# A change to a kernel

A Trainium2 kernel in raw Bass. Each change is traced through the code before it is run; then its result is given, and at the end why.

## The inputs

From the reference program:

~~~python
kernel_name = 'mk_decoder_preln_d2_seqx_r4_4f643d'
~~~

The reference program's inputs, by name, type and shape:

~~~text
x: float32 [4, 512, 256]
ctx_1024: float32 [4, 1601, 256]
L0_attn_norm_weight: float32 [256]
L0_attn_in_proj_w: float32 [1024, 256]
L0_attn_conv_w: float32 [512, 4]
L0_attn_conv_b: float32 [512]
L0_attn_x_proj_w: float32 [48, 512]
L0_attn_dt_proj_w: float32 [512, 16]
L0_attn_dt_proj_b: float32 [512]
L0_attn_A_log: float32 [512, 16]
L0_attn_D: float32 [512]
L0_attn_out_proj_w: float32 [256, 512]
L0_xattn_wq: float32 [256, 1024]
L0_xattn_wk: float32 [256, 1024]
L0_xattn_wv: float32 [256, 1024]
L0_xattn_wo: float32 [1024, 256]
L0_xattn_bo: float32 [256]
L0_xattn_w1: float32 [256, 1024]
L0_xattn_b1: float32 [1024]
L0_xattn_w2: float32 [1024, 256]
L0_xattn_b2: float32 [256]
L0_xattn_ln1_g: float32 [256]
L0_xattn_ln1_b: float32 [256]
L0_xattn_ln2_g: float32 [256]
L0_xattn_ln2_b: float32 [256]
L0_ffn_W_proj: float32 [256, 256]
L0_ffn_b_proj: float32 [256]
L0_ffn_W_gate: float32 [256, 8]
L0_ffn_W1: float32 [8, 256, 1024]
L0_ffn_b1: float32 [8, 1024]
L0_ffn_ln1_g: float32 [8, 1024]
L0_ffn_ln1_b: float32 [8, 1024]
L0_ffn_W2: float32 [8, 1024, 256]
L0_ffn_b2: float32 [8, 256]
L0_ffn_ln_g: float32 [256]
L0_ffn_ln_b: float32 [256]
L1_attn_in_proj_w: float32 [256, 1024]
L1_attn_conv_w: float32 [512, 1, 4]
L1_attn_conv_b: float32 [512]
L1_attn_x_proj_w: float32 [512, 33]
L1_attn_dt_w: float32 [512]
L1_attn_dt_b: float32 [512]
L1_attn_A_log: float32 [512, 16]
L1_attn_D: float32 [512]
L1_attn_out_proj_w: float32 [512, 256]
L1_xattn_Wq: float32 [256, 256]
L1_xattn_bq: float32 [256]
L1_xattn_Wk: float32 [256, 256]
L1_xattn_bk: float32 [256]
L1_xattn_Wv: float32 [256, 256]
L1_xattn_bv: float32 [256]
L1_xattn_Wo: float32 [256, 256]
L1_xattn_bo: float32 [256]
L1_ffn_Wfc_s: float32 [256, 1024]
L1_ffn_bfc_s: float32 [1024]
L1_ffn_Wproj_s: float32 [1024, 256]
L1_ffn_bproj_s: float32 [256]
L1_ffn_Wr: float32 [256, 8]
L1_ffn_Wfc: float32 [8, 256, 1024]
L1_ffn_bfc: float32 [8, 1024]
L1_ffn_Wproj: float32 [8, 1024, 256]
L1_ffn_bproj: float32 [8, 256]
~~~

## The kernel

This version passes the check below. Parts that the changes do not touch are left out, as marked.

~~~python
from contextlib import ExitStack
import numpy as np
import concourse.bass as bass
from concourse import mybir
STAGES = 3
F32 = mybir.dt.float32
U32 = mybir.dt.uint32
ALU = mybir.AluOpType
ACT = mybir.ActivationFunctionType
AX = mybir.AxisListType.X
B, T, D = 4, 512, 256
N = B * T
NT = N // 128
S = 1601
ST = 13
NH = 16
E = 8
HID = 1024
CAP = 512
TRASH = E * CAP
class Flow:
    def __init__(self, sem):
        self.names = ("pe", "act", "dve", "pool", "sp")
        self.q = {e: [] for e in self.names}
        self.new_sem = sem
        self.sem = {e: sem("s_" + e) for e in self.names}
        self.count = {}
        self.waited = {e: {} for e in self.names}
    def wait(self, eng, toks):
        for t in toks:
            if t is None:
                continue
            if isinstance(t, list):
                self.wait(eng, t)
                continue
            key, val = t
            if self.waited[eng].get(key, 0) < val:
                self.waited[eng][key] = val
                self.q[eng].append((None, self.sem[key], val))
    def put(self, eng, fn, toks, inc=True):
        self.wait(eng, toks)
        if not inc:
            self.q[eng].append((fn, None, 0))
            return None
        self.count[eng] = self.count.get(eng, 0) + 1
        self.q[eng].append((fn, self.sem[eng], 1))
        return (eng, self.count[eng])
    def dma(self, eng, key, fn, toks):
        if key not in self.sem:
            self.sem[key] = self.new_sem(key)
        self.wait(eng, toks)
        self.count[key] = self.count.get(key, 0) + 16
        self.q[eng].append((fn, self.sem[key], 16))
        return (key, self.count[key])
    def last(self, *engs):
        return [(e, self.count[e]) for e in engs if self.count.get(e)]
    def fence(self):
        now = self.last(*self.sem)
        for e in self.names:
            self.wait(e, [t for t in now if t[0] != e])
    def play(self, name, eng):
        for fn, sem, val in self.q[name]:
            if fn is None:
                eng.wait_ge(sem, val)
            elif sem is None:
                fn(eng)
            else:
                fn(eng).then_inc(sem, val)
class Ring:
    def __init__(self, aps):
        self.aps = list(aps)
        self.free = [[] for _ in self.aps]
        self.n = 0
    def take(self):
        i = self.n % len(self.aps)
        self.n += 1
        return i, self.aps[i], self.free[i]
    def done(self, i, *toks):
        self.free[i] = list(toks)
def build(nc, d, out):
    with ExitStack() as ctx:
        def sem(name):
            return ctx.enter_context(nc.semaphore(name))
        fl = Flow(sem)
        psum = ctx.enter_context(nc.psum_tensor("psum", [128, 8, 512], F32))
        uid = [0]
        def alloc(c, shape, dt=F32, name="t"):
            uid[0] += 1
            return c.enter_context(nc.sbuf_tensor(f"{name}{uid[0]}", shape, dt))
        def mm(o, lhsT, rhs, start, stop, *w, inc=False):
            return fl.put("pe", lambda e: e.matmul(o, lhsT, rhs, start=start, stop=stop), w, inc)
        def tr(o, i, *w, inc=False):
            n = i.shape[0]
            return fl.put("pe", lambda e: e.transpose(o, i, ident[0:n, 0:n]), w, inc)
        def act(o, i, f, *w, bias=0.0, scale=1.0, accum=None):
            return fl.put("act", lambda e: e.activation(o, i, f, bias=bias, scale=scale, accum_out=accum), w)
        def tt(eng, o, a, b, op, *w):
            return fl.put(eng, lambda e: e.tensor_tensor(o, a, b, op), w)
        def ts(eng, o, a, s1, s2, op0, op1, *w):
            if op1 is None:
                return fl.put(eng, lambda e: e.tensor_scalar(o, a, s1, None, op0), w)
            return fl.put(eng, lambda e: e.tensor_scalar(o, a, s1, s2, op0, op1), w)
        def stt(o, a, s, b, op0, op1, *w):
            return fl.put("dve", lambda e: e.scalar_tensor_tensor(out=o, in0=a, scalar=s, in1=b, op0=op0, op1=op1), w)
        def copy(eng, o, i, *w):
            if eng == "act":
                return fl.put(eng, lambda e: e.copy(o, i), w)
            return fl.put(eng, lambda e: e.tensor_copy(o, i), w)
        def red(o, i, op, *w, negate=False):
            return fl.put("dve", lambda e: e.tensor_reduce(o, i, AX, op, negate=negate), w)
        def rcp(o, i, *w):
            return fl.put("dve", lambda e: e.reciprocal(o, i), w)
        def fill(eng, o, v, *w):
            return fl.put(eng, lambda e: e.memset(o, v), w)
        def load(key, o, i, *w, eng="sp"):
            return fl.dma(eng, key, lambda e: e.dma_start(o, i), w)
        ident = alloc(ctx, [128, 128])[:, :]
        eps = alloc(ctx, [128, 1])[:, :]
        one = alloc(ctx, [128, 1])[:, :]
        c0 = fill("pool", ident, 0.0)
        c1 = fill("pool", eps, 1e-5)
        c1 = fill("pool", one, 1.0)
        c2 = fl.put("pool", lambda e: e.affine_select(out=ident, in_=ident, compare_op=ALU.not_equal, fill=1.0,
                                                      base=0, pattern=[[-1, 128]], channel_multiplier=1), [c0])
        for e in ("pe", "act", "dve"):
            fl.wait(e, [c2, c1])
        X = alloc(ctx, [128, NT, D])
        x_in = []
        for b in range(B):
            x_in.append(load(f"dx{b}", X[:, 4 * b:4 * b + 4, :], d["x"][b].rearrange("(t p) c -> p t c", p=128)))
        PVW = d["pv"].shape[1]
        PV = alloc(ctx, [128, PVW])
        pv_in = load("dpv", PV[:, :], d["pv"])
        for e in ("act", "dve", "pool"):
            fl.wait(e, [pv_in])
        def pv(name, n):
            o = d["pv_at"][name]
            return PV[:, o:o + n]
        def bc_load(c, name, n, key):
            o = d["bc_at"][name]
            t = alloc(c, [128, n], name="bc")
            tok = load(key, t[:, :], d["bc"][:, o:o + n].rearrange("a n -> (a n)").partition_broadcast(128))
            return t, tok
        x_ready = [[t] for t in x_in]
        def ln_stats(c, src, n, waits, wide=1, rows=None, name="st"):
            st = alloc(c, [128, n, 6 * wide], name=name)
            mv = alloc(c, [128, n, 2], name=name)
            sd = alloc(c, [128, n], name=name)
            rs = alloc(c, [128, n], name=name)
            return ln_stats_in(st, mv, sd, rs, src, n, waits, wide, rows)
        def ln_stats_in(st, mv, sd, rs, src, n, waits, wide=1, rows=None):
            toks = []
            pre = []
            if rows and min(rows) < 128:
                pre = [fill("dve", mv[:, :, :], 1.0, *waits)]
            for t in range(n):
                r = rows[t] if rows else 128
                a = src(t)
                w = a.shape[-1] // wide
                for k in range(wide):
                    s = fl.put("dve", lambda e, o=st[0:r, t, 6 * k:6 * k + 6], i=a[:, w * k:w * k + w]:
                               e.bn_stats(o, i), list(waits))
                toks.append((r, s))
            for t in range(n):
                r, s = toks[t]
                m = fl.put("dve", lambda e, o=mv[0:r, t, :], i=st[0:r, t, :]: e.bn_aggr(o, i), [s] + pre)
            q = act(sd[:, :], mv[:, :, 1], ACT.Sqrt, m, bias=eps)
            r = rcp(rs[:, :], sd[:, :], q)
            return mv, sd, rs, r
        def ln_apply(eng, o, i, mv, rs, t, *w, rows=128):
            return ts(eng, o, i, mv[0:rows, t, 0:1], rs[0:rows, t:t + 1], ALU.subtract, ALU.mult, *w)
        DR = {}
        def dram(name, shape):
            DR[name] = nc.dram_tensor(name, shape, F32, kind="Internal").ap()
            return DR[name]
        def mamba(L, R, rms):
            with ExitStack() as c:
                inw = alloc(c, [128, 2, 1024], name="inw")
                xpw = alloc(c, [128, 4, R + 32], name="xpw")
                dtw = alloc(c, [R, 512], name="dtw")
                outw = alloc(c, [128, 4, D], name="outw")
                w_in = load(L + "w", inw[:, :, :], d[L + "inw"])
                w_in = load(L + "w", xpw[:, :, :], d[L + "xpw"])
                w_in = load(L + "w", dtw[:, :], d[L + "dtw"])
                w_in = load(L + "w", outw[:, :, :], d[L + "outw"])
                scr = dram(L + "scr", [B, 32, T])
                xn_r = Ring([alloc(c, [128, D], name="xn")[:, :] for _ in range(4)])
                hT_r = Ring([alloc(c, [128, 2, T], name="hT") for _ in range(1)])
                xs_r = Ring([alloc(c, [128, 4, T + 3], name="xs") for _ in range(1)])
                sz_r = Ring([alloc(c, [128, 4, T], name="sz") for _ in range(2)])
                xc_r = Ring([alloc(c, [128, 4, T], name="xc") for _ in range(2)])
                dt_r = Ring([alloc(c, [128, 4, T], name="dt") for _ in range(2)])
                u_r = Ring([alloc(c, [128, 4, T], name="u") for _ in range(2)])
                tmp_r = Ring([alloc(c, [128, 4, T], name="tmp") for _ in range(1)])
                xd_r = Ring([alloc(c, [R + 32, T], name="xd") for _ in range(2)])
                bc_r = Ring([alloc(c, [128, 2, 4, T], name="bcr") for _ in range(2)])
                a_r = Ring([alloc(c, [128, T], name="a")[:, :] for _ in range(3)])
                bu_r = Ring([alloc(c, [128, T], name="bu")[:, :] for _ in range(4)])
                h_r = Ring([alloc(c, [128, T], name="h")[:, :] for _ in range(3)])
                hc_r = Ring([alloc(c, [128, T], name="hc")[:, :] for _ in range(3)])
                yt = alloc(c, [128, 4, T], name="yt")
                yt_free = []
                A = alloc(c, [128, 64], name="A")
                banks = Ring([psum[:, 4 + i, :] for i in range(4)])
                y_free = [[] for _ in range(4)]
# ... lines 206 to 301 left out
                def step(g):
                    return next(g, None)
# ... lines 304 to 306 left out
                def fetch(b, g):
                    i, bcs, fr = bc_r.take()
                    for j in range(2):
                        tk = load(L + f"bc{i}", bcs[:, j, :, :],
                                  scr[b, 16 * j + 4 * g:16 * j + 4 * g + 4, :].partition_broadcast(128),
                                  sts[b]["bc"], fr)
                    return i, bcs, tk
# ... lines 314 to 368 left out
        def to_features(src, o, banks, waits, ofree, pe_w=()):
            bk = [banks.take() for _ in range(2)]
            for t in range(4):
                for k in range(2):
                    p = tr(bk[k][1][:, 128 * t:128 * t + 128], src(t)[:, 128 * k:128 * k + 128],
                           waits(t), bk[k][2], inc=(t == 3 and k == 1))
            e0 = copy("act", o[:, 0, :], bk[0][1], p, ofree)
            banks.done(bk[0][0], e0)
            e1 = copy("dve", o[:, 1, :], bk[1][1], p, ofree)
            banks.done(bk[1][0], e1)
            return p, [e0, e1]
        def xattn0():
            with ExitStack() as c:
                wq = alloc(c, [128, 2, 1024], name="wq")
                w_q = load("x0wq", wq[:, :, :], d["x0wq"])
                g1, tg = bc_load(c, "x0ln1_g", D, "x0bc")
                b1, tg = bc_load(c, "x0ln1_b", D, "x0bc")
                g2, tg = bc_load(c, "x0ln2_g", D, "x0bc")
                b2, tg = bc_load(c, "x0ln2_b", D, "x0bc")
                bo, tg = bc_load(c, "x0bo", D, "x0bc")
                bb2, tg = bc_load(c, "x0b2", D, "x0bc")
                for e in ("pool", "dve"):
                    fl.wait(e, [tg])
                P = [alloc(c, [128, 8, D], name="P") for _ in range(B)]
# ... lines 393 to 433 left out
                    def ctx_load(b):
                        ib, cx, fc = cx_r.take()
                        tk = load(f"cx{ib}", cx[:, 0:12, :], ctx_d[b, 0:1536, :].rearrange("(t p) c -> p t c", p=128), fc)
                        tk = load(f"cx{ib}", cx[0:rows[12], 12, :], ctx_d[b, 1536:S, :], fc)
                        return ib, cx, tk
# ... lines 439 to 468 left out
                        def g_tile(t, kk):
                            q = rows[t]
                            jk, kn, tkn = kk
                            for f in range(2):
                                for h in range(2):
                                    p = mm(psum[:, 2 * f + h, :], cx[0:q, t, 128 * f:128 * f + 128],
                                           kn[0:q, 512 * h:512 * h + 512], t == 0, t == ST - 1, tkn,
                                           g_free if t == 0 else None, inc=(f == 1 and h == 1))
                            kn_r.done(jk, p)
                            return p
# ... lines 479 to 506 left out
                Q = alloc(c, [128, NT, D], name="Q")
# ... lines 508 to 608 left out
        def ffn0():
            with ExitStack() as c:
# ... lines 611 to 620 left out
                w_p = load("m0w", wg[:, :, :], d["m0wg"])
                bp, tb_ = bc_load(c, "m0bp", D, "m0bc")
                lg_, tb_ = bc_load(c, "m0ln_g", D, "m0bc")
                lb_, tb_ = bc_load(c, "m0ln_b", D, "m0bc")
                for e in ("pool", "dve"):
                    fl.wait(e, [tb_])
                banks = Ring([psum[:, i, :] for i in range(4)])
                mvx, sdx, rsx, r = ln_stats(c, lambda t: X[:, t, :], NT, [q for b in range(B) for q in x_ready[b]])
                XF = alloc(c, [128, NT, D], name="XF")
# ... lines 630 to 727 left out
                def weights(e):
                    i, W1, f1 = W1r.take()
                    j, W2, f2 = W2r.take()
                    k, b1, f3 = b1r.take()
                    l, b2, f4 = b2r.take()
                    tk = load(f"m0e{i}", W1[:, :, :], d["m0W1"][e], f1)
                    tk = load(f"m0e{i}", W2[:, :, :], d["m0W2"][e], f2)
                    o = d["bc_at"]["m0b1"] + HID * e
                    tk = load(f"m0e{i}", b1[:, :], d["bc"][:, o:o + HID].rearrange("a n -> (a n)").partition_broadcast(128), f3)
                    o = d["bc_at"]["m0b2"] + D * e
                    tk = load(f"m0e{i}", b2[:, :], d["bc"][:, o:o + D].rearrange("a n -> (a n)").partition_broadcast(128), f4)
                    return i, W1, W2, b1, b2, tk
                def rows_in(e):
                    i, xe, f = xe_r.take()
                    tk = load(f"m0x{i}", xe[:, :, :], buf[CAP * e:CAP * e + CAP, :].rearrange("(t p) c -> p t c", p=128), f, sc)
                    return i, xe, tk
# ... lines 744 to 747 left out
                    ixe, xe, xtk = nx
                    if e + 1 < E:
                        nw = weights(e + 1)
                        nx = rows_in(e + 1)
                    it, xT, fx = xT_r.take()
                    p, ev = to_features(lambda t: xe[:, t, :], xT, banks, lambda t: xtk, fx)
                    xe_r.done(ixe, p)
                    ihn, hN, fn = hN_r.take()
                    hb = []
                    for t in range(4):
                        i, ps, fr = h_r.take()
                        for h in range(2):
                            for k in range(2):
                                p = mm(ps[:, h, :], xT[:, k, 128 * t:128 * t + 128], W1[:, k, 512 * h:512 * h + 512],
                                       k == 0, k == 1, ev, wtk, fr, inc=(h == 1 and k == 1))
                        v = tt("dve", hN[:, t, :].rearrange("p (a n) -> p a n", a=2), ps,
                               b1[:, :].rearrange("p (a n) -> p a n", a=2), ALU.add, p, fn, wtk)
                        h_r.done(i, v)
                        hb.append(v)
                    xT_r.done(it, p)
                    mv, sd, rs, r = ln_stats_in(*stb, lambda t: hN[:, t, :], 4, hb, 2)
                    nn = [ln_apply("dve", hN[:, t, :], hN[:, t, :], mv, rs, t, r) for t in range(4)]
                    iht, hT, fh = hT_r.take()
                    gs = []
                    for o in range(8):
                        i, bank, fr = banks.take()
                        for t in range(4):
                            p = tr(bank[:, 128 * t:128 * t + 128], hN[:, t, 128 * o:128 * o + 128], nn, fr, inc=(t == 3))
                        g0 = act(hT[:, o, :], bank, ACT.Gelu, p, fh, bias=pv("m0ln1_b", 64)[:, 8 * e + o:8 * e + o + 1],
                                 scale=pv("m0ln1_g", 64)[:, 8 * e + o:8 * e + o + 1])
                        banks.done(i, g0)
                        gs.append(g0)
                    hN_r.done(ihn, p)
                    io, ob, fo = ob_r.take()
                    oo = []
                    for t in range(4):
                        i, bank, fr = banks.take()
                        for o in range(8):
                            p = mm(bank[:, 0:D], hT[:, o, 128 * t:128 * t + 128], W2[:, o, :], o == 0, o == 7, gs[o], fr,
                                   inc=(o == 7))
                        v = tt("dve", ob[:, t, :], bank[:, 0:D], b2[:, :], ALU.add, p, fo)
                        banks.done(i, v)
                        oo.append(v)
                    hT_r.done(iht, p)
                    W1r.done(iw, p)
                    W2r.done(iw, p)
                    b1r.done(iw, v)
                    b2r.done(iw, v)
                    od = load(f"m0o{io}", res[CAP * e:CAP * e + CAP, :].rearrange("(t p) c -> p t c", p=128), ob[:, :, :], oo)
                    ob_r.done(io, od)
                R = alloc(c, [128, NT, D], name="R")
                done = fl.last("m0o0", "m0o1")
                gw = []
                for t in range(NT):
                    gt = fl.dma("pool", f"m0g{t}", lambda e, t=t: e.indirect_dma_start(
                        R[:, t, :], None, res, bass.IndirectOffsetOnAxis(ap=get_i[:, t:t + 1], axis=0)), [q6, zd, done])
                    gw.append(ts("dve", R[:, t, :], R[:, t, :], ws[:, t:t + 1], None, ALU.mult, None, gt, wt))
                mv, sd, rs, r = ln_stats(c, lambda t: R[:, t, :], NT, gw)
                for t in range(NT):
                    v = ln_apply("dve", R[:, t, :], R[:, t, :], mv, rs, t, r)
                    v = tt("pool", R[:, t, :], R[:, t, :], lg_[:, :], ALU.mult, v)
                    v = tt("pool", R[:, t, :], R[:, t, :], lb_[:, :], ALU.add, v)
                    v = tt("pool", X[:, t, :], X[:, t, :], R[:, t, :], ALU.add, v)
                    x_ready[t // 4] = [v]
            fl.fence()
        def xattn1():
            with ExitStack() as c:
                wq = alloc(c, [128, 2, 512], name="wq")
                wk = alloc(c, [128, 2, 512], name="wk")
                wv = alloc(c, [128, 2, D], name="wv")
                wo = alloc(c, [128, 2, D], name="wo")
                for n, t in (("x1wq", wq), ("x1wk", wk), ("x1wv", wv), ("x1wo", wo)):
                    w_in = load("x1w", t[:, :, :], d[n])
                bv, tb_ = bc_load(c, "x1bv", D, "x1bc")
                bo, tb_ = bc_load(c, "x1bo", D, "x1bc")
                for e in ("pool", "dve"):
                    fl.wait(e, [tb_])
                mask = alloc(c, [128, 128], name="mask")
                z = fill("pool", mask[:, :], 0.0)
                mk = fl.put("pool", lambda e: e.affine_select(out=mask[:, :], in_=mask[:, :], compare_op=ALU.is_ge,
                            fill=-1e30, base=0, pattern=[[-1, 128]], channel_multiplier=1), [z])
                banks = Ring([psum[:, i, :] for i in (4, 5)])
                obank = Ring([psum[:, i, :] for i in (6, 7)])
                mv, sd, rs, r = ln_stats(c, lambda t: X[:, t, :], NT, [q for b in range(B) for q in x_ready[b]])
                fn_r = Ring([alloc(c, [128, 4, D], name="fn") for _ in range(1)])
                fT_r = Ring([alloc(c, [128, 2, T], name="fT") for _ in range(1)])
                cT_r = Ring([alloc(c, [128, 2, T], name="cT") for _ in range(2)])
                q_r = Ring([alloc(c, [128, 4, T], name="q") for _ in range(2)])
                k_r = Ring([alloc(c, [128, 4, T], name="k") for _ in range(2)])
                v_r = Ring([alloc(c, [128, 4, D], name="v") for _ in range(2)])
                p_r = Ring([alloc(c, [128, 4, T], name="p") for _ in range(2)])
                pT_r = Ring([alloc(c, [128, T], name="pT")[:, :] for _ in range(4)])
                nm_r = Ring([alloc(c, [128, 4], name="nm")[:, :] for _ in range(4)])
                sm_r = Ring([alloc(c, [128, NH], name="sm")[:, :] for _ in range(2)])
                o_r = Ring([alloc(c, [128, D], name="o")[:, :] for _ in range(2)])
                oT_r = Ring([alloc(c, [128, 2, 128], name="oT") for _ in range(2)])
                s_free = []
                for b in range(B):
                    ic, cT, fc = cT_r.take()
                    ct = load(f"x1c{ic}", cT[:, :, :], d["x1ctxT"][b], fc)
                    i_f, fn, ff = fn_r.take()
                    w = [ln_apply("dve", fn[:, t, :], X[:, 4 * b + t, :], mv, rs, 4 * b + t, r, ff) for t in range(4)]
                    it, fT, ft = fT_r.take()
                    p, ev = to_features(lambda t: fn[:, t, :], fT, banks, lambda t: w[t], ft)
                    fn_r.done(i_f, p)
                    iq, q, fq = q_r.take()
                    ik, k_, fk = k_r.take()
                    iv, v_, fv = v_r.take()
                    qk = []
                    for g in range(4):
                        for dst, src, wgt, bias, eng, fd in ((q, fT, wq, "x1bq", "act", fq), (k_, cT, wk, "x1bk", "dve", fk)):
                            i, bank, fr = banks.take()
                            for k in range(2):
                                p = mm(bank, wgt[:, k, 128 * g:128 * g + 128], src[:, k, :], k == 0, k == 1,
                                       ev, ct, w_in, fr, inc=(k == 1))
                            if eng == "act":
                                e0 = act(dst[:, g, :], bank, ACT.Identity, p, fd, bias=pv(bias, 4)[:, g:g + 1])
                            else:
                                e0 = ts("dve", dst[:, g, :], bank, pv(bias, 4)[:, g:g + 1], None, ALU.add, None, p, fd)
                            banks.done(i, e0)
                            qk.append(e0)
                    fT_r.done(it, p)
                    vv = []
                    for t in range(4):
                        i, bank, fr = banks.take()
                        for k in range(2):
                            p = mm(bank[:, 0:D], cT[:, k, 128 * t:128 * t + 128], wv[:, k, :], k == 0, k == 1, ct, w_in, fr,
                                   inc=(k == 1))
                        e0 = tt("dve", v_[:, t, :], bank[:, 0:D], bv[:, :], ALU.add, p, fv)
                        banks.done(i, e0)
                        vv.append(e0)
                    cT_r.done(ic, p)
                    for qt in range(4):
                        W = 128 * (qt + 1)
                        ism, sm, fsm = sm_r.take()
                        iob, obk, fob = obank.take()
                        for g in range(4):
                            for i in range(4):
                                ps = psum[:, i, 0:W]
                                lo = 32 * i
                                mm(ps, q[lo:lo + 16, g, 128 * qt:128 * qt + 128], k_[lo:lo + 16, g, 0:W], True, False,
                                   qk, s_free)
                            for i in range(4):
                                p = mm(psum[:, i, W - 128:W], ident, mask[:, :], False, True, mk, inc=True)
                            inm, nm, fnm = nm_r.take()
                            m0 = red(nm, psum[:, 0:4, 0:W], ALU.max, p, fnm)
                            m1 = ts("dve", nm, nm, -0.25, None, ALU.mult, None, m0)
                            ip, pp, fp = p_r.take()
                            for i in range(4):
                                h = 4 * g + i
                                ex = act(pp[:, i, 0:W], psum[:, i, 0:W], ACT.Exp, m1, fp, fsm, bias=nm[:, i:i + 1],
                                         scale=0.25, accum=sm[:, h:h + 1])
                            s_free = [ex]
                            nm_r.done(inm, ex)
                            for i in range(4):
                                h = 4 * g + i
                                ib, bank, fr = banks.take()
                                for kt in range(qt + 1):
                                    p = tr(bank[:, 128 * kt:128 * kt + 128], pp[:, i, 128 * kt:128 * kt + 128], ex, fr,
                                           inc=(kt == qt))
                                ipt, pT, fpt = pT_r.take()
                                e0 = copy("dve" if i % 2 else "act", pT[:, 0:W], bank[:, 0:W], p, fpt)
                                banks.done(ib, e0)
                                for kt in range(qt + 1):
                                    po = mm(obk[:, 16 * h:16 * h + 16], pT[:, 128 * kt:128 * kt + 128],
                                            v_[:, kt, 16 * h:16 * h + 16], kt == 0, kt == qt, e0, vv, fob, inc=(kt == qt))
                                pT_r.done(ipt, po)
                            p_r.done(ip, p)
                        rr = rcp(sm, sm, ex)
                        io, o, fo = o_r.take()
                        on = tt("dve", o.rearrange("p (h j) -> p h j", h=NH), obk[:, 0:D].rearrange("p (h j) -> p h j", h=NH),
                                sm.unsqueeze(2).to_broadcast([128, NH, 16]), ALU.mult, rr, po, fo)
                        sm_r.done(ism, on)
                        obank.done(iob, on)
                        i, bank, fr = banks.take()
                        for k in range(2):
                            p = tr(bank[:, 128 * k:128 * k + 128], o[:, 128 * k:128 * k + 128], on, fr, inc=(k == 1))
                        io2, oT, fo2 = oT_r.take()
                        e0 = copy("act", oT[:, :, :], bank[:, 0:256].rearrange("p (k n) -> p k n", k=2), p, fo2)
                        banks.done(i, e0)
                        o_r.done(io, p)
                        i, bank, fr = banks.take()
                        for k in range(2):
                            p = mm(bank[:, 0:D], oT[:, k, :], wo[:, k, :], k == 0, k == 1, e0, fr, inc=(k == 1))
                        oT_r.done(io2, p)
                        t = 4 * b + qt
                        xa = tt("dve", X[:, t, :], X[:, t, :], bank[:, 0:D], ALU.add, p)
                        banks.done(i, xa)
                        xb = tt("pool", X[:, t, :], X[:, t, :], bo[:, :], ALU.add, xa)
                    q_r.done(iq, po)
                    k_r.done(ik, po)
                    v_r.done(iv, po)
                    x_ready[b] = [xb]
            fl.fence()
        def ffn1():
            with ExitStack() as c:
                wr = alloc(c, [128, 2, E], name="wr")
                bpr = alloc(c, [E, D], name="bpr")
                w_r = load("m1r", wr[:, :, :], d["m1wr"])
                w_r = load("m1r", bpr[:, :], d["m1bproj"])
                bs, tb_ = bc_load(c, "m1bps", D, "m1r")
                fl.wait("pool", [tb_])
                W1r = Ring([alloc(c, [128, 2, HID], name="W1") for _ in range(2)])
                W2r = Ring([alloc(c, [128, 8, D], name="W2") for _ in range(2)])
                def weights(e):
                    i, W1, f1 = W1r.take()
                    j, W2, f2 = W2r.take()
                    tk = load(f"m1e{i}", W1[:, :, :], d["m1W1"][e], f1)
                    tk = load(f"m1e{i}", W2[:, :, :], d["m1W2"][e], f2)
                    return i, W1, W2, tk
                nw = weights(0)
                banks = Ring([psum[:, i, :] for i in range(4)])
                mv, sd, rs, r = ln_stats(c, lambda t: X[:, t, :], NT, [q for b in range(B) for q in x_ready[b]])
                fT = alloc(c, [128, 2, N], name="fT")
                lg = alloc(c, [128, NT, E], name="lg")
                fn_r = Ring([alloc(c, [128, 4, D], name="fn") for _ in range(2)])
                fw, lgw = [], []
                for b in range(B):
                    i_f, fn, ff = fn_r.take()
                    w = [ln_apply("dve", fn[:, t, :], X[:, 4 * b + t, :], mv, rs, 4 * b + t, r, ff) for t in range(4)]
                    p, ev = to_features(lambda t: fn[:, t, :], fT[:, :, T * b:T * b + T], banks, lambda t: w[t], [])
                    fn_r.done(i_f, p)
                    fw.append(ev)
                    i, bank, fr = banks.take()
                    for t in range(4):
                        for k in range(2):
                            p = mm(bank[:, E * t:E * t + E], fT[:, k, T * b + 128 * t:T * b + 128 * t + 128], wr[:, k, :],
                                   k == 0, k == 1, ev, w_r, fr, inc=(k == 1))
                    v = copy("dve", lg[:, 4 * b:4 * b + 4, :], bank[:, 0:4 * E].rearrange("p (t e) -> p t e", e=E), p)
                    banks.done(i, v)
                    lgw.append(v)
                m1 = alloc(c, [128, NT], name="m1")
                m2 = alloc(c, [128, NT], name="m2")
                o1 = alloc(c, [128, NT, E], name="o1")
                o2 = alloc(c, [128, NT, E], name="o2")
                pr = alloc(c, [128, NT, E], name="pr")
                l2 = alloc(c, [128, NT, E], name="l2")
                ss = alloc(c, [128, NT], name="ss")
                gate = alloc(c, [128, NT, E], name="gate")
                gT = alloc(c, [E, N], name="gT")
                _, v = first_max(c, lg[:, :, :], lgw, m1, o1)
                u = tt("dve", pr[:, :, :], lg[:, :, :], m1[:, :].unsqueeze(2).to_broadcast([128, NT, E]), ALU.subtract, v)
                u = act(pr[:, :, :], pr[:, :, :], ACT.Exp, u)
                s = red(ss[:, :], pr[:, :, :], ALU.add, u)
                s = rcp(ss[:, :], ss[:, :], s)
                u = tt("dve", pr[:, :, :], pr[:, :, :], ss[:, :].unsqueeze(2).to_broadcast([128, NT, E]), ALU.mult, s)
                v = stt(l2[:, :, :], o1[:, :, :], -3e38, lg[:, :, :], ALU.mult, ALU.add, v)
                _, v = first_max(c, l2[:, :, :], v, m2, o2)
                v = tt("dve", o1[:, :, :], o1[:, :, :], o2[:, :, :], ALU.add, v)
                v = tt("dve", gate[:, :, :], pr[:, :, :], o1[:, :, :], ALU.mult, v, u)
                s = red(ss[:, :], gate[:, :, :], ALU.add, v)
                s = rcp(ss[:, :], ss[:, :], s)
                gt = tt("dve", gate[:, :, :], gate[:, :, :], ss[:, :].unsqueeze(2).to_broadcast([128, NT, E]), ALU.mult, s)
                acc = [None] * NT
                for b in range(B):
                    i, bank, fr = banks.take()
                    for t in range(4):
                        p = tr(bank[0:E, 128 * t:128 * t + 128], gate[:, 4 * b + t, :], gt, fr, inc=(t == 3))
                    e0 = copy("act", gT[:, T * b:T * b + T], bank[0:E, :], p)
                    banks.done(i, e0)
                    for t in range(4):
                        n = 4 * b + t
                        i, bank, fr = banks.take()
                        p = mm(bank[:, 0:D], gT[:, 128 * n:128 * n + 128], bpr[:, :], True, True, e0, w_r, fr, inc=True)
                        v = tt("pool", X[:, n, :], X[:, n, :], bs[:, :], ALU.add, mv_done(r), fl.last("dve"))
                        acc[n] = tt("dve", X[:, n, :], X[:, n, :], bank[:, 0:D], ALU.add, p, v)
                        banks.done(i, acc[n])
                hT_r = Ring([alloc(c, [128, 8, T], name="hT") for _ in range(2)])
                hb = Ring([psum[:, 4 + i, :] for i in range(4)])
                for e in range(E + 1):
                    iw, W1, W2, wtk = nw
                    if e < E:
                        nw = weights(e + 1)
                    for b in range(B):
                        ih, hT, fh = hT_r.take()
                        gs = []
                        for o in range(8):
                            i, bank, fr = hb.take()
                            for k in range(2):
                                p = mm(bank, W1[:, k, 128 * o:128 * o + 128], fT[:, k, T * b:T * b + T], k == 0, k == 1,
                                       fw[b], wtk, fr, inc=(k == 1))
                            g0 = act(hT[:, o, :], bank, ACT.Gelu_apprx_tanh, p, fh,
                                     bias=pv("m1b", 72)[:, 8 * e + o:8 * e + o + 1])
                            hb.done(i, g0)
                            gs.append(g0)
                        for t in range(4):
                            n = 4 * b + t
                            i, bank, fr = banks.take()
                            for o in range(8):
                                p = mm(bank[:, 0:D], hT[:, o, 128 * t:128 * t + 128], W2[:, o, :], o == 0, o == 7, gs[o], fr,
                                       inc=(o == 7))
                            if e < E:
                                acc[n] = stt(X[:, n, :], bank[:, 0:D], gate[:, n, e:e + 1], X[:, n, :], ALU.mult, ALU.add,
                                             p, acc[n], gt)
                            else:
                                acc[n] = tt("dve", X[:, n, :], X[:, n, :], bank[:, 0:D], ALU.add, p, acc[n])
                            banks.done(i, acc[n])
                        hT_r.done(ih, p)
                        if e == E:
                            x_ready[b] = [acc[4 * b + 3]]
                    W1r.done(iw, p)
                    W2r.done(iw, p)
            fl.fence()
        def mv_done(r):
            return r
        stages = [lambda: mamba("A", 16, True), xattn0, ffn0, lambda: mamba("B", 1, False), xattn1, ffn1]
        for s in stages[:STAGES]:
            s()
        for b in range(B):
            o = load("dout", out[b].rearrange("(t p) c -> p t c", p=128), X[:, 4 * b:4 * b + 4, :], x_ready[b])
        fl.wait("sp", [o])
        block = ctx.enter_context(nc.Block())
        @block.sync
        def _(eng):
            fl.play("sp", eng)
        @block.gpsimd
        def _(eng):
            fl.play("pool", eng)
        @block.scalar
        def _(eng):
            fl.play("act", eng)
        @block.vector
        def _(eng):
            fl.play("dve", eng)
        @block.tensor
        def _(eng):
            fl.play("pe", eng)
def _rows(w):
    k, f = w.shape
    return np.ascontiguousarray(w.reshape(k // 128, 128, f).transpose(1, 0, 2))
def _cols(v):
    return v.reshape(-1, 128).T
def layout(i):
    a = {}
    a["x"] = i["x"]
    a["ctx"] = i["ctx_1024"]
    pvs, bcs = [], []
    a["Ainw"] = _rows(i["L0_attn_in_proj_w"].T)
    a["Axpw"] = _rows(i["L0_attn_x_proj_w"].T)
    a["Adtw"] = i["L0_attn_dt_proj_w"].T
    a["Aoutw"] = _rows(i["L0_attn_out_proj_w"].T)
    a["Binw"] = _rows(i["L1_attn_in_proj_w"])
    xp = i["L1_attn_x_proj_w"]
    a["Bxpw"] = _rows(np.concatenate([xp[:, 32:33], xp[:, 0:32]], axis=1))
    a["Bdtw"] = i["L1_attn_dt_w"].reshape(1, 512)
    a["Boutw"] = _rows(i["L1_attn_out_proj_w"])
    for L, s, conv, dtb in (("A", "L0_attn_", i["L0_attn_conv_w"], "dt_proj_b"),
                            ("B", "L1_attn_", i["L1_attn_conv_w"].reshape(512, 4), "dt_b")):
        pvs.append((L + "A_log", i[s + "A_log"].reshape(4, 128, 16).transpose(1, 0, 2).reshape(128, 64)))
        pvs.append((L + "cw", conv.reshape(4, 128, 4).transpose(1, 0, 2).reshape(128, 16)))
        pvs.append((L + "cb", _cols(i[s + "conv_b"])))
        pvs.append((L + "dtb", _cols(i[s + dtb])))
        pvs.append((L + "D", _cols(i[s + "D"])))
    pvs.append(("Anw", _cols(i["L0_attn_norm_weight"])))
    for n in ("wq", "wk", "wv", "wo", "w1", "w2"):
        a["x0" + n] = _rows(i["L0_xattn_" + n])
    pvs.append(("x0b1", _cols(i["L0_xattn_b1"])))
    for n in ("ln1_g", "ln1_b", "ln2_g", "ln2_b", "bo", "b2"):
        bcs.append(("x0" + n, i["L0_xattn_" + n]))
    a["m0wp"] = _rows(i["L0_ffn_W_proj"])
    a["m0wg"] = _rows(i["L0_ffn_W_gate"])
    a["m0W1"] = np.stack([_rows(w) for w in i["L0_ffn_W1"]])
    a["m0W2"] = np.stack([_rows(w) for w in i["L0_ffn_W2"]])
    pvs.append(("m0ln1_g", _cols(i["L0_ffn_ln1_g"].reshape(-1))))
    pvs.append(("m0ln1_b", _cols(i["L0_ffn_ln1_b"].reshape(-1))))
    bcs += [("m0bp", i["L0_ffn_b_proj"]), ("m0ln_g", i["L0_ffn_ln_g"]), ("m0ln_b", i["L0_ffn_ln_b"]),
            ("m0b1", i["L0_ffn_b1"].reshape(-1)), ("m0b2", i["L0_ffn_b2"].reshape(-1))]
    def slots(w):
        r = np.zeros((w.shape[0], 16, 32), w.dtype)
        r[:, :, 0:16] = w.reshape(w.shape[0], 16, 16)
        return r.reshape(w.shape[0], 512)
    a["x1wq"] = _rows(slots(i["L1_xattn_Wq"].T))
    a["x1wk"] = _rows(slots(i["L1_xattn_Wk"].T))
    a["x1wv"] = _rows(i["L1_xattn_Wv"].T)
    a["x1wo"] = _rows(i["L1_xattn_Wo"].T)
    a["x1ctxT"] = np.stack([_rows(t[0:512].T) for t in i["ctx_1024"]])
    pvs.append(("x1bq", _cols(slots(i["L1_xattn_bq"].reshape(1, 256))[0])))
    pvs.append(("x1bk", _cols(slots(i["L1_xattn_bk"].reshape(1, 256))[0])))
    bcs += [("x1bv", i["L1_xattn_bv"]), ("x1bo", i["L1_xattn_bo"])]
    a["m1wr"] = _rows(i["L1_ffn_Wr"])
    a["m1bproj"] = i["L1_ffn_bproj"]
    a["m1W1"] = np.stack([_rows(w) for w in i["L1_ffn_Wfc"]] + [_rows(i["L1_ffn_Wfc_s"])])
    a["m1W2"] = np.stack([_rows(w) for w in i["L1_ffn_Wproj"]] + [_rows(i["L1_ffn_Wproj_s"])])
    pvs.append(("m1b", _cols(np.concatenate([i["L1_ffn_bfc"].reshape(-1), i["L1_ffn_bfc_s"]]))))
    bcs.append(("m1bps", i["L1_ffn_bproj_s"]))
    at, n = {}, 0
    for k, v in pvs:
        at[k] = n
        n += v.shape[1]
    a["pv"] = np.concatenate([v for _, v in pvs], axis=1)
    bat, n = {}, 0
    for k, v in bcs:
        bat[k] = n
        n += v.shape[0]
    a["bc"] = np.concatenate([v for _, v in bcs]).reshape(1, -1)
    return {k: np.ascontiguousarray(v) for k, v in a.items()}, at, bat
def kernel(**inputs):
    import concourse.bacc as _bacc
    from concourse.bass_utils import run_bass_kernel_spmd as _run
    arrays, at, bat = layout({k: np.asarray(v) for k, v in inputs.items()})
    nc = _bacc.Bacc("TRN2", target_bir_lowering=False, num_devices=1)
    d = {k: nc.dram_tensor("in_" + k, v.shape, mybir.dt.from_np(v.dtype), kind="ExternalInput").ap()
         for k, v in arrays.items()}
    d["pv_at"], d["bc_at"] = at, bat
    out = nc.dram_tensor("out_0", (B, T, D), F32, kind="ExternalOutput").ap()
    build(nc, d, out)
    r = _run(nc, [{"in_" + k: v for k, v in arrays.items()}], core_ids=[0])
    return r.results[0]["out_0"]
~~~

## The check

Each version is built for the chip and then run in the instruction-level simulator with its race detector on. The run must end, and the outputs must be finite and agree with the reference within bounds. A version can fail by a data race, a semaphore race, a deadlock, NaN or inf, wrong values, a read of memory that it has not written, or a refusal by the build. The simulator fills memory that was never written with NaN and refuses most reads of bytes that still belong to an earlier tile.

## Change 1, to the kernel above

~~~diff
--- before.py
+++ after.py
@@ -2,7 +2,7 @@
 import numpy as np
 import concourse.bass as bass
 from concourse import mybir
-STAGES = 3
+STAGES = 6
 F32 = mybir.dt.float32
 U32 = mybir.dt.uint32
 ALU = mybir.AluOpType
~~~

### Trace

1. The diff has one hunk: `STAGES = 3` becomes `STAGES = 6`. The slice `stages[:STAGES]` now also runs `mamba("B", 1, False)`, `xattn1` and `ffn1`. That adds tensors and semaphores under the keys `B*`, `x1w`, `x1bc`, `x1c*`, `m1r` and `m1e*`, and reuses all eight PSUM banks. X is updated three more times before `dout`.

2. Mamba B: the shape differs from stage A only in R. `dtw` is [1,512], `xpw` is [128,4,33] and `xd` is [33,512]. The layout puts the dt column first, matching R=1. The scratch tensor is `Bscr`, a new name. Most of the body is left out, so only the printed fetch can be checked: its two loads share `bc{i}`, and the last token is the one returned. Space is no larger than in stage A.

3. xattn1 scores: do row tiles clash in a bank? For g, head i uses partitions 32i to 32i+15 and bank i, so four row tiles go to four banks. Each starts at 0/32/64/96. The mask product then adds at columns W-128 to W with start False, where the score product set the bits. At qt=0, W=128; at qt=3, W=512, one full bank. The mask keeps p-j >= 0, so it is causal. `red` waits for the last mask product, the Exp waits on m1, and `s_free = [ex]` holds the next g. This closes with `qk, s_free`.

4. Output bank: each head writes columns 16h to 16h+15 with start at kt==0. That clears the bank's bits, but the earlier heads are complete and their data remains. `on` waits rr and po, then `obank.done(iob, on)` protects reuse. Banks 4 and 5 alternate for transposes, each freed by its reader.

5. Rings across batches: q, k and v are freed with po, later than every score product on PE, whose matmuls complete in program order. cT slot 0 is reloaded at b=2 after p of b=0, and PE had waited its first 16. `x1w` has four loads and `w_in` is the fourth token, 64, so a full total is awaited. `x1bc` awaits 32 of 32. Nothing fails here.

6. ffn1 weights: `weights(e)` puts two loads on `m1e{i}` and returns the second token. Expert 0 awaits 32. Expert 2 reuses slot 0 only after the last product of expert 0, then awaits 64. Expert 8 is fetched at e=7. All totals are full totals.

7. ffn1 router loads: which value does PE await? The lines are `w_r = load("m1r", wr...)`, giving 16, `w_r = load("m1r", bpr...)`, giving 32, and `bs, tb_ = bc_load(c, "m1bps", D, "m1r")`, giving 48. Pool waits 48. PE, in `k == 0, k == 1, ev, w_r, fr`, waits `m1r >= 32`.

8. Is the third DMA ordered against that wait? All three are issued from SP with no waits between them. The Trainium skill's "DMA: Bandwidth & Descriptors" says each engine posts its own +1, completion is not FIFO per issuing engine, and two DMAs in flight sharing a semaphore can meet an intermediate value with the wrong increments. Thus 16 from bs plus 16 from wr satisfies 32 with bpr unfinished, or wr may be the one missing.

9. Does another PE wait cover 48? `ev` comes from ACT and DVE copies, which follow `ln_apply` and r. Only Pool waits `tb_`, and none of those instructions depends on Pool work issued after it. The fence precedes these loads. The Pool add of bs occurs later than the router product. Nothing closes it.

10. Rest of ffn1: `gate` waits v and u, so ss may be rewritten. Pool's X add waits all previous DVE work, and the DVE add waits v. Each logits column group finishes before the next start. `acc[n]` chains the nine expert updates, and the final store awaits the last DVE update per batch. The body of `first_max` is left out. Space is roughly X 16 KiB, weights 32, fT 16, hT 32, gT 8, fn 8, well below the limit.

11. Weighing: the printed attention paths hold together. The intermediate wait at 32 of 48 on `m1r` stands out against every other printed key, where the last total is awaited. Data would probably land in time, since normalisation precedes the read, so wrong values are unlikely. A detector that judges which increments can meet a wait should report it first. The forecast is a semaphore race at the router product of ffn1.

Verdict before the run: it fails with a semaphore race (chance of passing: 22 in 100).

### Result

The version failed with a semaphore race.

~~~text
SemaphoreRace: PE (I-18989) waits for semaphore $161 m1r >= 32, which can be met by SP (I-419) (incremented it to 16), SP (I-420) (incremented it to 32) and also by SP (I-420) (incremented it to 32), SP (I-421) (incremented it to 48): on hardware the wait may pass after either.
~~~

## Trying a fix

Steps 7 to 9 found this fault: SP's I-419, I-420 and I-421 are the loads of wr, bpr and bs on m1r, and PE's I-18989 asks for 32 of 48. PE must await the full total; binding w_r to the third token supplies it without another semaphore.

~~~diff
--- before.py
+++ after.py
@@ -946,6 +946,6 @@
                 w_r = load("m1r", wr[:, :, :], d["m1wr"])
                 w_r = load("m1r", bpr[:, :], d["m1bproj"])
-                bs, tb_ = bc_load(c, "m1bps", D, "m1r")
-                fl.wait("pool", [tb_])
+                bs, w_r = bc_load(c, "m1bps", D, "m1r")
+                fl.wait("pool", [w_r])
                 W1r = Ring([alloc(c, [128, 2, HID], name="W1") for _ in range(2)])
                 W2r = Ring([alloc(c, [128, 8, D], name="W2") for _ in range(2)])
~~~

Both router and bias products now take w_r at 48, the sum of all three loads, so no subset of increments meets the wait. Pool already awaited that value. The bs load depends on nothing from PE after the fence, so no cycle arises, and neither space nor the semaphore count grows. The remaining risk is a second fault that the race hid in the left-out mamba B lines or first_max, or in values; the other printed keys await full totals. Chance of passing: 88 in 100.

The patched version passed the check.

The run confirms that the race on `m1r` is gone and that the simulator's check then finds nothing else in the six stages; the patched version was not run on a chip. The patch cures the fault: the wait for 48 counts every increment of the three loads. PE now waits also for `bs`, which only Pool reads. The printed lines show no other place to mend.

## Why change 1 failed

Before the change, `stages[:STAGES]` with `STAGES = 3` never called `ffn1`, and only that protected these lines. The deciding rule, from the message and the Trainium skill's DMA page, is that increments of DMAs in flight on one semaphore can fill each other's count.

A chip is exposed too: PE could read `wr` before its data has landed. The normalisation work in between gives the loads time to land, but it does not order them before the read. This version was not run on a chip.

The trace in hindsight. Steps 7 to 9 decided it and hold. Recounted, `x1w` is 64 of 64, `x1bc` 32 of 32 and `m1e{i}` 32 for the first expert in its slot and 32 more for each later one. Step 2 rested on left-out lines of `mamba`, step 10 on the left-out `first_max`. Step 2 compares shapes alone: the call `mamba("B", 1, False)` also changes `rms`, which is used only in left-out lines. Step 11's remark that data would probably land in time is an estimate. The patched version passes with all six stages in place, which settles those doubts for the simulator but not for the chip.

To carry over. When a change switches on code that had not run, list every DMA put on each semaphore and compare each wait with the total in flight. A wait for 32 while an unordered third load can bring the count to 48 does not show that the first two have landed.
